# A change to a kernel

A Trainium2 kernel in raw Bass for eight cores. Each change is traced through the code before it is run; then its result is given, and at the end why.

## The inputs

From the reference program:

~~~python
kernel_name = 'mk_seq_postln_d1_jaxref_1024_cd1a77'
~~~

The reference program's inputs, by name, type and shape, before any split over the cores:

~~~text
L0_attn_x: float32 [16, 2048, 1024]
L0_attn_w_qkv: float32 [1024, 3072]
L0_attn_w_out: float32 [2048, 1024]
L0_attn_alpha: float32 [16]
L0_attn_beta: float32 [16]
L0_ffn_w_gate: int32 [3072, 1024]
L0_ffn_w_up: int32 [3072, 1024]
L0_ffn_w_down: int32 [1024, 3072]
~~~

## The kernel

This version passes the check below. Parts that the changes do not touch are left out, as marked.

~~~python
import numpy as np
import ml_dtypes
from contextlib import ExitStack
import concourse.bass as bass
import concourse.mybir as mybir
from concourse.bass_utils import run_bass_kernel_spmd
F32 = mybir.dt.float32
BF16 = mybir.dt.bfloat16
I32 = mybir.dt.int32
AF = mybir.ActivationFunctionType
OP = mybir.AluOpType
NCORE = 8
SEQ = 2
T = 2048
DM = 1024
NH = 16
ST = 512
NST = T // ST
NCH = ST // 128
NJ = DM // 128
NU = 3072 // 128
# ... lines 22 to 28 stand in the diff
S127_2 = float(np.float32(1.0) / (np.float32(127.0) * np.float32(127.0)))
INV_EPS = 1.0e6
CV = {
    "tiny": (0, 1e-18),
    "neghalf": (1, -0.5),
    "eps_ln": (2, 1e-5),
    "inv_dm": (3, 1.0 / 1024.0),
# ... lines 36 to 50 stand in the diff
DVE_PRO = ("kphi0 sk0.0 sk0.1 qphi0 dr0.0 dr0.1 kv0 sv0.0 sv0.1 stc0 nu0.0 "
           "nu0.1 of0.0 of0.1 kphi1 sk1.0 sk1.1 qphi1 dr1.0 dr1.1 kv1 sv1.0 "
           "sv1.1 stc1 nu1.0 nu1.1 of1.0 of1.1 kphi2 sk2.0 sk2.1 qphi2 dr2.0 "
# ... lines 54 to 59 stand in the diff
          "r1.2 r1.3 nmb1 kv1 sv1.0 sv1.1 qphi1 "
          "dr1.0 h0 dr1.1 h1 stc1 nu1.0 nu1.1 h2 of1.0 o0 o1 o2 o3 h3 of1.1 "
          "h4 kphi2 sk2.0 h5 sk2.1 kv2 sv2.0 h6 sv2.1 h7 qphi2 h8 dr2.0 "
          "dr2.1 h9 stc2 nu2.0 nu2.1 h10 of2.0 kphi3 h11 of2.1 sk3.0 h12 "
          "sk3.1 kv3 sv3.0 h13 sv3.1 h14 qphi3 h15 dr3.0 dr3.1 h16 stc3 "
          "nu3.0 nu3.1 h17 of3.0 h18 of3.1 h19 h20 h21 h22 h23")
PE_END = ("w0 w1 n0.0 n0.1 n1.0 n1.1 g0 g1 g2 g3 g4 g5 g6 g7 g8 g9 g10 g11 "
          "g12 g13 g14 g15 g16 g17 g18 g19 g20 g21 g22 g23 f0 f1 f2 f3")
ACT_END = ("sqa0 sqa1 s0 s1 sqb0 s2 sqb1 s3 s4 s5 s6 s7 s8 s9 s10 s11 s12 s13 "
           "s14 s15 s16 s17 s18 s19 s20 s21 s22 s23 fsq0 fsq1 fsq2 fsq3")
DVE_END = ("z0.0 z0.1 z0.2 z0.3 z1.0 z1.1 nma0 z1.2 z1.3 nma1 y0 y1 r0.0 r0.1 "
           "r0.2 r0.3 r1.0 r1.1 nmb0 r1.2 r1.3 nmb1 h0 h1 h2 h3 o0 o1 h4 o2 o3 "
           "h5 h6 h7 h8 h9 h10 h11 h12 h13 h14 h15 h16 h17 h18 h19 h20 h21 h22 "
           "h23 fr0.0 fr0.1 fnm0 fr1.0 fr1.1 fnm1 fo0 fr2.0 fr2.1 fnm2 fo1 "
           "fr3.0 fr3.1 fnm3 fo2 fo3")
# ... lines 75 to 84 stand in the diff
            if kind in FROM_NEXT:
# ... lines 86 to 91 stand in the diff
    return (0 if sg == 0 else W_STEPS + 40 * (sg - 1)) + h2 * NJ + j
def n_step(sg, h2, m):
    return W_STEPS + 40 * sg + (W_STEPS if sg + 1 < NSG else 0) + h2 * NCK + m
def ring_source(n):
    if n < W_STEPS:
        return "w", 0, n // NJ, n % NJ
    sg, r = divmod(n - W_STEPS, 40)
    if sg + 1 < NSG:
        if r < W_STEPS:
            return "w", sg + 1, r // NJ, r % NJ
        r -= W_STEPS
    return "n", sg, r // NCK, r % NCK
def g_last(m):
    return 0
# ... lines 106 to 112 stand in the diff
def gu_stored(kind, M):
    last = g_last if kind == "g" else u_last
    return M // NCK == last(M % NCK)
def is_cast(n):
    kind, sg, h2, i = ring_source(n)
    return sg == 0 if kind == "w" else sg <= d_last(h2 * NCK + i)
# ... lines 119 to 137 stand in the diff
    x_in = nc.dram_tensor("x", [SEQ, T, DM], F32, kind="ExternalInput").ap()
    wq_in = nc.dram_tensor("wq", [12, 128, 2048], F32,
                           kind="ExternalInput").ap()
    wo_in = nc.dram_tensor("wo", [W_STEPS, 128, 1024], F32,
                           kind="ExternalInput").ap()
    wg_in = nc.dram_tensor("wg", [NCK, 128, 2048], I32,
                           kind="ExternalInput").ap()
    wu_in = nc.dram_tensor("wu", [NCK, 128, 2048], I32,
# ... lines 146 to 156 left out
    wq_s = nc.dram_tensor("wq_s", [12, 128, 2048], BF16, kind="Internal").ap()
    wg_s = nc.dram_tensor("wg_s", [NCK, 128, 2048], BF16, kind="Internal").ap()
    wu_s = nc.dram_tensor("wu_s", [NCK, 128, 2048], BF16, kind="Internal").ap()
    wo_s = nc.dram_tensor("wo_s", [W_STEPS, 128, 1024], BF16,
                          kind="Internal").ap()
    wd_s = nc.dram_tensor("wd_s", [N_STEPS, 128, 1024], BF16,
# ... lines 163 to 165 left out
    def sb(name, cols, dt, parts=128):
        return e(nc.sbuf_tensor(name, [parts, cols], dt))
    cv_sb = sb("cv_sb", 8, F32)
    bones_sb = sb("bones_sb", 128, BF16)
    ident_sb = sb("ident_sb", 128, BF16)
    ones1_sb = sb("ones1_sb", 128, F32, 1)
    ab_sb = sb("ab_sb", 2 * NH, F32, 1)
    dtmp_sb = sb("dtmp_sb", 2 * NH, F32, 1)
    dbc_sb = sb("dbc_sb", 2 * NH, F32)
    dcols_sb = sb("dcols_sb", 16, F32)
    states_sb = sb("states_sb", 32, F32)
    wq_buf = sb("wq_buf", 3 * 2048, BF16)
    wg_buf = sb("wg_buf", 3 * 2048, BF16)
    wu_buf = sb("wu_buf", 3 * 2048, BF16)
    ring = sb("ring", NR * 1024, BF16)
    xT = sb("xT", NJ * ST, BF16)
    work = sb("work", NCH * DM, F32)
    ebuf = sb("ebuf", 1024, F32)
    kphi = sb("kphi", 1024, F32)
    kvb = sb("kvb", 1024, F32)
    qb = [sb(f"qb{i}", 1024, F32) for i in range(2)]
    runs = sb("runs", 8 * ST, F32)
    denr = [sb(f"denr{i}", 1024, BF16) for i in range(2)]
    denc = [sb(f"denc{i}", 1024, F32) for i in range(2)]
    concat = sb("concat", 2 * NJ * ST, BF16)
    y1T = sb("y1T", NJ * ST, BF16)
    xy = [sb(f"xy{i}", NCH * DM, BF16) for i in range(3)]
# ... lines 193 to 199 stand in the diff
    A_ps = e(nc.psum_tensor("A_ps", [128, 1024], F32))
    B_ps = e(nc.psum_tensor("B_ps", [128, 1024], F32))
    C_ps = e(nc.psum_tensor("C_ps", [128, 1024], F32))
    D_ps = e(nc.psum_tensor("D_ps", [128, 1024], F32))
    def bank(c):
        return (C_ps, D_ps)[c // 2][:, (c % 2) * 512:(c % 2) * 512 + 512]
    def w_bank(sg, h2, c):
        if sg == NSG - 1 and h2 == 1:
            return f_bank(c // 2, c % 2)
        return bank(c)
    def n_bank(sg, h2, c):
        return w_bank(sg + 1, h2, c)
# ... lines 212 to 224 stand in the diff
        return dst.ap().rearrange("p (j t) -> p j t", j=NJ)[
            :, :, c * 128:(c + 1) * 128]
    def sem(name):
        return e(nc.semaphore(name))
    s_const = sem("s_const")
    s_x0 = [sem(f"s_x0{i}") for i in range(NCH)]
    s_xbf = [sem(f"s_xbf{i}") for i in range(NSG)]
    s_xt = sem("s_xt")
    s_yt = sem("s_yt")
    s_wq = [sem(f"s_wq{i}") for i in range(3)]
# ... lines 235 to 248 stand in the diff
    p_bc = sem("p_bc")
    p_tx = sem("p_tx")
    p_ty = sem("p_ty")
    p_k = sem("p_k")
# ... lines 253 to 263 stand in the diff
    a_q = sem("a_q")
    a_ln = sem("a_ln")
    a_rc = sem("a_rc")
# ... lines 267 to 275 left out
    v_kv = sem("v_kv")
# ... lines 277 to 287 left out
    v_h = sem("v_h")
    v_r2 = sem("v_r2")
    v_o = sem("v_o")
# ... lines 291 to 297 stand in the diff
        else:
            done = c_wu if gu_cast(kind, M) else s_wu
# ... lines 300 to 317 stand in the diff
        ring_stored(eng, n_step(d_last(i), i // NCK, i % NCK))
    def x_t(sg):
        return xT if sg else y1T
    def two(ap):
        return ap.rearrange("p (o t) -> p o t", o=2)
    def q_twice(a, jj):
        return qb[a % 2][:, jj * 512:(jj + 1) * 512].rearrange(
            "p (o t) -> p o t", o=1).broadcast_to([128, 2, 512])
    def ks_runs(jj):
        return runs[:, jj * 2048 + 1024:jj * 2048 + 2048]
    def kv_runs(jj):
        return runs[:, jj * 2048:jj * 2048 + 1024]
    block = e(nc.Block())
    @block.sync
    def _(s):
        for dst, src in ((cv_sb, cv_in), (bones_sb, bones_in),
                         (ident_sb, ident_in), (ones1_sb, ones1_in), (ab_sb, ab_in)):
# ... lines 335 to 353 stand in the diff
                    in_=xy[sg % 3][:, c * DM:(c + 1) * DM].rearrange(
                        "p (j f) -> p j f", j=NJ),
                    transpose=True).then_inc(s_xt, 16)
        def y1_transpose(sg):
            for c in range(NCH):
                s.wait_ge(v_y1, sg * 4 + c + 1)
                s.wait_ge(p_u, NU * sg)
                s.dma_start(
                    out=t_cols(y1T, c),
                    in_=xy[sg % 3][:, c * DM:(c + 1) * DM].rearrange(
                        "p (j f) -> p j f", j=NJ),
                    transpose=True).then_inc(s_yt, 16)
# ... lines 366 to 422 stand in the diff
            s.dma_start(out=f_tile(i), in_=wd_s[i]).then_inc(s_wdl, 16)
        def store_last(c):
            r0 = (NST - 1) * ST + c * 128
            s.wait_ge(v_o, 4 * (NSG - 1) + c + 1)
            s.dma_start(out=out_d[SEQ - 1, r0:r0 + 128, :],
# ... lines 428 to 465 stand in the diff
    @block.gpsimd
    def _(g):
        def cast_x(sg):
            sq, st = divmod(sg, NST)
            if sg >= 3:
                g.wait_ge(v_r2, 8 * (sg - 2))
            for c in range(NCH):
                r0 = st * ST + c * 128
# ... lines 474 to 476 left out
        def cast_x0():
            for c in range(NCH):
                g.dma_start(out=xy[0][:, c * DM:(c + 1) * DM],
# ... lines 480 to 514 stand in the diff
                r0 = st * ST + c * 128
                g.wait_ge(v_o, 4 * sg + c + 1)
                g.dma_start(out=out_d[sq, r0:r0 + 128, :],
# ... lines 518 to 548 stand in the diff
                    store_out(sg - 1)
                    if sg + 2 < NSG:
                        cast_x(sg + 2)
        g.wait_ge(s_out, 64 * (NSG - 1))
    @block.tensor
    def _(t):
        t.wait_ge(v_dec, 1)
# ... lines 556 to 568 stand in the diff
        def transposes(src, c, done):
            for j in range(NJ):
                m = t.transpose(t_bank(c)[:, j, :],
                                src[:, c * DM + j * 128:c * DM + j * 128 + 128],
                                ident_sb[:])
            m.then_inc(done, 1)
        def unit(wbuf, U, ps):
            woff = (U // 2 % 3) * 2048 + U % 2 * 1024
            for ki in range(NJ):
                m = t.matmul(
                    ps[:, U % 2 * 512:U % 2 * 512 + 512],
                    wbuf[:, woff + ki * 128:woff + (ki + 1) * 128],
                    y1T[:, ki * ST:(ki + 1) * ST],
                    start=(ki == 0), stop=(ki == NJ - 1))
            return m
        for c in range(NCH):
# ... lines 585 to 617 stand in the diff
                if n_den:
                    t.wait_ge(a_ln, n_den)
                for dec in range(2):
                    m = t.matmul(B_ps[:, dec * 512:(dec + 1) * 512],
                                 bones_sb[:],
                                 denr[b][:, dec * 512:(dec + 1) * 512],
# ... lines 624 to 626 left out
            elif kind == "tx":
                t.wait_ge(s_xbf[1], 64)
                t.wait_ge(v_ex, NCH)
# ... lines 630 to 634 left out
            elif kind in ("w", "wp"):
                h2, js = a, range(NJ)
                if kind == "wp":
                    h2, js = 0, range(a, b + 1)
                elif sg == 0 and a == 0:
                    js = range(6, NJ)
                for j in js:
                    n = w_step(sg, h2, j)
                    ring_landed(t, n)
                    if h2 == 0:
                        t.wait_ge(v_of, 8 * sg + j + 1)
                    for dec in range(2):
                        kt = dec * NJ + j
                        for c in range(NCH):
                            if j == 0 and dec == 0:
                                if h2 == 1 and sg == NSG - 1:
                                    t.wait_ge(a_q, NPR * NSG)
                                    t.wait_ge(a_ln, 2 * NPR * NSG)
# ... lines 653 to 659 stand in the diff
                                    t.wait_ge(v_h, NU * sg)
                            m = t.matmul(
# ... lines 662 to 669 stand in the diff
            elif kind == "n":
                for k in range(6 * b, 6 * b + 6):
                    n = n_step(sg, a, k)
                    ring_landed(t, n)
                    for half in range(2):
                        kt = 2 * k + half
                        for c in range(NCH):
                            if kt == 0:
                                if sg == NSG - 2:
# ... lines 679 to 682 left out
                                else:
                                    t.wait_ge(v_z, 8 * (sg + 1) + 4 + c + 1)
                            m = t.matmul(
# ... lines 686 to 693 stand in the diff
                U = sg * NU + a
                M = U // 2
                if a == 0 and sg == 0:
                    t.wait_ge(a_ey, NCH)
                elif a == 0:
                    t.wait_ge(s_yt, 64 * sg)
                r_done = 8 * (sg - 1) + (4 if sg + 1 < NSG else 0) + a + 1
# ... lines 701 to 704 left out
                gu_landed(t, "g", M)
                unit(wg_buf, U, C_ps).then_inc(p_g, 1)
# ... lines 707 to 710 left out
                gu_landed(t, "u", M)
                unit(wu_buf, U, D_ps).then_inc(p_u, 1)
            elif kind == "f":
                if a == 0:
                    t.wait_ge(s_wdl, 16 * N_STEPS)
                if a < 2:
                    t.wait_ge(v_r2, 8 * (NSG - 2) + 4 + 2 * a + 2)
                elif a == 2:
                    t.wait_ge(a_sil, NU * NSG)
                for h2 in range(2):
                    for kt in range(NU):
                        if a == 0 and h2 == 0:
                            t.wait_ge(v_h, NU * sg + kt + 1)
                        m = t.matmul(
                            f_bank(a, h2),
                            hbuf[:, kt * ST + a * 128:kt * ST + a * 128 + 128],
                            f_tile(h2 * NCK + kt // 2)[
# ... lines 728 to 731 left out
    def _(s):
        s.wait_ge(s_const, 80)
        s.activation(dtmp_sb[:], ab_sb[:], AF.Sigmoid).then_inc(a_dec, 1)
        s.wait_ge(a_dec, 1)
        s.activation(dtmp_sb[:], dtmp_sb[:], AF.Relu,
# ... lines 737 to 743 stand in the diff
                s.wait_ge(p_tx, NCH + a + 1)
                s.activation(t_cols(xT, a), t_bank(a), AF.Copy).then_inc(
                    a_ex, 1)
            elif kind == "ey" and sg == 0:
# ... lines 748 to 770 stand in the diff
                    s.wait_ge(v_of, n - 1)
                s.activation(denc[b][:], B_ps[:], AF.Ln,
                             bias=cvap("tiny")).then_inc(a_ln, 1)
                s.wait_ge(a_ln, n + 1)
                s.activation(denc[b][:], denc[b][:], AF.Exp,
                             scale=-1.0).then_inc(a_rc, 1)
            elif kind in ("sqa", "sqb"):
# ... lines 778 to 798 left out
                s.activation(rs, rs, AF.Exp, scale=cvap("neghalf")).then_inc(
                    a_rsta if kind == "sqa" else a_rstb, 1)
            elif kind == "fsq":
# ... lines 802 to 815 left out
                s.activation(rs, rs, AF.Exp, scale=cvap("neghalf")).then_inc(
                    a_rstb, 1)
            elif kind == "s":
                U = sg * NU + a
                s.wait_ge(p_g, U + 1)
                if U >= 4:
                    s.wait_ge(v_h, U - 3)
                s.activation(sgb[U % 4][:],
                             C_ps[:, U % 2 * 512:U % 2 * 512 + 512], AF.Silu,
                             scale=cvap("inv127")).then_inc(a_sil, 1)
    @block.vector
    def _(v):
# ... lines 828 to 831 left out
        v.tensor_copy(dbc_sb[:], A_ps[:, 0:2 * NH]).then_inc(v_dc, 1)
        for c in range(NCH):
# ... lines 834 to 836 left out
        for dec in range(2):
            for hd in range(2):
                p0 = hd * 64
                v.tensor_copy(
                    dcols_sb[p0:p0 + 64, dec * 8:dec * 8 + 8],
                    dbc_sb[p0:p0 + 64, dec * NH:(dec + 1) * NH].rearrange(
                        "p (j h) -> p j h", h=2)[:, :, hd]).then_inc(v_dc, 1)
        v.wait_ge(v_dc, 5)
        def scans(sg, a, jj, src, dst, kd):
            j = 2 * a + jj
            for dec in range(2):
                sidx = j * 4 + kd * 2 + dec
                v.tensor_tensor_scan(
                    dst[:, dec * 512:(dec + 1) * 512],
                    dcols_sb[:, dec * 8 + j:dec * 8 + j + 1]
                    .broadcast_to([128, 512]),
                    src[:, jj * 512:(jj + 1) * 512],
# ... lines 854 to 860 stand in the diff
                v.wait_ge(a_k, idx + 1)
                v.scalar_tensor_tensor(kphi[:], ebuf[:], 1.0, kphi[:],
                                       OP.min, OP.add).then_inc(v_kphi, 1)
            elif kind == "sk":
                v.wait_ge(v_kphi, idx + 1)
                if idx:
                    v.wait_ge(v_dr, 2 * idx)
                    v.wait_ge(v_st, idx)
# ... lines 869 to 876 stand in the diff
                if idx:
                    v.wait_ge(v_of, 2 * idx)
                scans(sg, a, b, kvb, kv_runs(b), 0)
            elif kind == "qphi":
                v.wait_ge(a_q, idx + 1)
                q = qb[a % 2]
                v.scalar_tensor_tensor(q[:], ebuf[:], 1.0, q[:], OP.min,
# ... lines 884 to 891 left out
            elif kind == "stc":
                v.wait_ge(v_scan, 8 * (idx + 1))
                v.tensor_copy(
                    states_sb[:, 8 * a:8 * a + 8],
                    runs.ap().rearrange("p (n t) -> p n t", n=8)[:, :, 511]
# ... lines 897 to 902 left out
            elif kind == "of":
                v.wait_ge(v_nu, n + 1)
                v.wait_ge(a_rc, n + 1)
                v.scalar_tensor_tensor(
                    concat.ap().rearrange("p (d e t) -> p d e t", d=2,
                                          e=NJ)[:, :, 2 * a + b, :],
                    two(denc[b].ap()), INV_EPS, two(kv_runs(b)), OP.min,
                    OP.mult).then_inc(v_of, 1)
            elif kind == "z":
                if b == 0:
                    v.wait_ge(p_ring, w_step(sg, a, NJ - 1) + 1)
                    if sg == 0:
                        for c in range(NCH):
# ... lines 916 to 946 left out
            elif kind == "h":
                U = sg * NU + a
                v.wait_ge(a_sil, U + 1)
                v.wait_ge(p_u, U + 1)
                v.tensor_tensor(hbuf[:, a * ST:(a + 1) * ST],
                                D_ps[:, U % 2 * 512:U % 2 * 512 + 512],
                                sgb[U % 4][:], OP.mult).then_inc(v_h, 1)
            elif kind == "r":
                v.wait_ge(p_ring, n_step(sg, a, NCK - 1) + 1)
                v.wait_ge(v_y1, 4 * min(sg + 2, NSG))
# ... lines 957 to 1006 left out
def _prep_weights(w_qkv, w_out, w_gate, w_up, w_down):
    def tile_kmaj(w, t):
        return (w[:, t * 128:(t + 1) * 128].reshape(NJ, 128, 128)
                .transpose(1, 0, 2).reshape(128, NJ * 128))
    wq = np.empty((12, 128, 2048), dtype=np.float32)
    for pr in range(NPR):
        for t, first in enumerate((8, 0, 16)):
            for sub in range(2):
                wq[3 * pr + t][:, sub * 1024:(sub + 1) * 1024] = tile_kmaj(
                    w_qkv, first + 2 * pr + sub)
    wo = np.empty((W_STEPS, 128, 1024), dtype=np.float32)
    for h2 in range(2):
        for j in range(NJ):
            for dec in range(2):
                r0 = (dec * NJ + j) * 128
                wo[h2 * NJ + j][:, dec * 512:(dec + 1) * 512] = w_out[
                    r0:r0 + 128, h2 * 512:(h2 + 1) * 512]
# ... lines 1024 to 1026 left out
    wg = np.empty((NCK, 128, 2048), dtype=np.int32)
    wu = np.empty((NCK, 128, 2048), dtype=np.int32)
# ... lines 1029 to 1033 left out
    for h2 in range(2):
        for kt in range(NU):
            o = kt % 2 * 512
            wd[h2 * NCK + kt // 2][:, o:o + 512] = wdT[
                kt * 128:(kt + 1) * 128, h2 * 512:(h2 + 1) * 512]
# ... lines 1039 to 1052 left out
    for name, (idx, val) in CV.items():
# ... lines 1054 to 1078 left out
~~~

## The check

Each version is built for the chip and then run in the instruction-level simulator with its race detector on. The run must end, and the outputs must be finite and agree with the reference within bounds. A version can fail by a data race, a semaphore race, a deadlock, NaN or inf, wrong values, a read of memory that it has not written, or a refusal by the build. The simulator fills memory that was never written with NaN and refuses most reads of bytes that still belong to an earlier tile.

## Change 1, to the kernel above

~~~diff
--- before.py
+++ after.py
@@ -22,7 +22,9 @@
 NCK = NU // 2
 NPR = NJ // 2
 NSG = SEQ * NST
-NR = 6
+NR = 14
+NR0 = 8
+NHELD = 3
 W_STEPS = 2 * NJ
 N_STEPS = NU
 NSTEP = NSG * W_STEPS + (NSG - 1) * N_STEPS
@@ -36,15 +38,23 @@
     "inv127": (4, float(np.float32(1.0) / np.float32(127.0))),
     "neg_eps8": (5, -1e-8),
 }
-PE_PRO = ("k0 q0 v0 k1 den0.0 den0.1 q1 v1 k2 den1.0 den1.1 q2 v2 tx0 tx1 k3 "
-          "den2.0 den2.1 q3 v3 tx2 tx3 den3.0 den3.1 wp0.5")
-PE_CY = ("k0 w0 v0 w1 q0 ty0 ty1 n0.0 den0.0 n0.1 den0.1 ty2 ty3 k1 n1.0 n1.1 v1 q1 "
+PE_PRO = ("k0 q0 v0 k1 den0.0 den0.1 q1 v1 tx0 tx1 k2 tx2 tx3 den1.0 den1.1 "
+          "hk0 hv0 q2 v2 k3 hq0 den2.0 den2.1 hk1 hv1 q3 v3 hq1 den3.0 den3.1 "
+          "wp0.5")
+PE_C0 = ("w0 hk2 w1 den0.0 den0.1 hv2 ty0 ty1 ty2 ty3 hq2 g0 den1.0 g1 den1.1 "
+         "g2 g3 g4 g5 g6 g7 k3 g8 g9 g10 den2.0 g11 den2.1 g12 v3 g13 g14 q3 "
+         "g15 g16 g17 den3.0 g18 den3.1 g19 g20 g21 g22 g23")
+PE_CY = ("k0 w0 v0 w1 q0 n0.0 den0.0 n0.1 den0.1 k1 n1.0 n1.1 v1 q1 "
          "g0 g1 den1.0 g2 den1.1 g3 k2 g4 g5 v2 g6 g7 q2 g8 g9 g10 den2.0 "
          "k3 g11 den2.1 g12 v3 g13 g14 q3 g15 g16 g17 den3.0 g18 den3.1 "
          "g19 g20 g21 g22 g23")
-ACT_PRO = ("ek0 eq0 rc0.0 rc0.1 ek1 eq1 rc1.0 rc1.1 ek2 eq2 ex0 ex1 "
-           "rc2.0 rc2.1 ek3 eq3 ex2 ex3 rc3.0 rc3.1")
-ACT_CY = ("ek0 sqa0 eq0 sqa1 ey0 ey1 rc0.0 rc0.1 ey2 ey3 ek1 sqb0 eq1 sqb1 "
+ACT_PRO = ("ek0 eq0 ek1 rc0.0 rc0.1 eq1 ex0 ex1 ek2 ex2 ex3 rc1.0 rc1.1 "
+           "xk0 xv0 eq2 ek3 xq0 rc2.0 rc2.1 xk1 xv1 eq3 xq1 rc3.0 rc3.1")
+ACT_C0 = ("ek0 eq0 xk2 ek1 sqa0 sqa1 xv2 eq1 rc0.0 rc0.1 ey0 ey1 ey2 ey3 xq2 "
+          "s0 rc1.0 s1 rc1.1 s2 s3 ek2 s4 s5 s6 s7 eq2 s8 s9 s10 rc2.0 ek3 "
+          "s11 rc2.1 s12 s13 s14 eq3 s15 s16 s17 rc3.0 s18 rc3.1 "
+          "s19 s20 s21 s22 s23")
+ACT_CY = ("ek0 sqa0 eq0 sqa1 rc0.0 rc0.1 ek1 sqb0 eq1 sqb1 "
           "s0 s1 rc1.0 s2 rc1.1 s3 ek2 s4 s5 s6 s7 eq2 s8 s9 s10 rc2.0 ek3 "
           "s11 rc2.1 s12 s13 s14 eq3 s15 s16 s17 rc3.0 s18 rc3.1 "
           "s19 s20 s21 s22 s23")
@@ -54,6 +64,14 @@
            "dr2.1 kv2 sv2.0 sv2.1 stc2 nu2.0 nu2.1 of2.0 of2.1 kphi3 sk3.0 "
            "sk3.1 qphi3 dr3.0 dr3.1 kv3 sv3.0 sv3.1 stc3 nu3.0 nu3.1 of3.0 "
            "of3.1")
+DVE_C0 = ("kphi0 sk0.0 sk0.1 z0.0 z0.1 z0.2 z0.3 qphi0 dr0.0 dr0.1 kv0 "
+          "sv0.0 sv0.1 stc0 nu0.0 nu0.1 z1.0 z1.1 nma0 z1.2 z1.3 nma1 kphi1 "
+          "sk1.0 sk1.1 y0 y1 qphi1 dr1.0 dr1.1 of0.0 of0.1 kv1 sv1.0 h0 sv1.1 "
+          "h1 stc1 nu1.0 nu1.1 h2 of1.0 h3 of1.1 "
+          "h4 kphi2 sk2.0 h5 sk2.1 kv2 sv2.0 h6 sv2.1 h7 qphi2 h8 dr2.0 "
+          "dr2.1 h9 stc2 nu2.0 nu2.1 h10 of2.0 kphi3 h11 of2.1 sk3.0 h12 "
+          "sk3.1 kv3 sv3.0 h13 sv3.1 h14 qphi3 h15 dr3.0 dr3.1 h16 stc3 "
+          "nu3.0 nu3.1 h17 of3.0 h18 of3.1 h19 h20 h21 h22 h23")
 DVE_CY = ("kphi0 sk0.0 sk0.1 z0.0 z0.1 z0.2 z0.3 kv0 sv0.0 sv0.1 z1.0 z1.1 "
           "nma0 z1.2 z1.3 nma1 qphi0 dr0.0 y0 dr0.1 stc0 nu0.0 nu0.1 y1 "
           "of0.0 r0.0 r0.1 r0.2 r0.3 of0.1 kphi1 sk1.0 sk1.1 r1.0 r1.1 nmb0 "
@@ -75,10 +93,12 @@
 FROM_NEXT = ("k", "v", "q", "den", "ek", "eq", "rc", "kphi", "sk", "kv", "sv",
              "qphi", "dr", "stc", "nu", "of", "wp", "tx",
              "ex")
+HELD = ("hk", "hv", "hq", "xk", "xv", "xq")
 FROM_LAST = ("n", "r", "nmb", "sqb", "o")
-def steps(pro, cyc, end):
+def steps(pro, first, cyc, end):
     for cy in range(-1, NSG):
-        for tok in (pro if cy < 0 else cyc if cy + 1 < NSG else end).split():
+        order = pro if cy < 0 else first if cy == 0 else cyc
+        for tok in (order if cy + 1 < NSG else end).split():
             kind = tok.rstrip("0123456789.")
             nums = tok[len(kind):].split(".")
             sg = cy
@@ -86,6 +106,8 @@
                 sg = cy + 1
             elif kind in FROM_LAST:
                 sg = cy - 1
+            elif kind in HELD:
+                sg = 1
             if 0 <= sg < NSG:
                 yield kind, sg, int(nums[0]), int(nums[-1])
 def w_step(sg, h2, j):
@@ -106,7 +128,7 @@
 def u_last(m):
     return 0
 def d_last(i):
-    return 0
+    return 1 if i % 3 == 2 else 0
 def gu_cast(kind, M):
     last = g_last if kind == "g" else u_last
     return M // NCK <= last(M % NCK)
@@ -119,19 +141,31 @@
 def is_stored(n):
     kind, sg, h2, i = ring_source(n)
     return sg == (0 if kind == "w" else d_last(h2 * NCK + i))
+def ring_slot(n):
+    return n % NR0 if n < W_STEPS else (n - W_STEPS) % NR
+def ring_last(n):
+    if n < W_STEPS + NR0:
+        return n - NR0
+    return n - NR if n >= W_STEPS + NR else -1
+def ring_next(n):
+    return n + NR0 if n < W_STEPS else n + NR
 def ring_loads(n):
-    return 16 * sum(is_cast(k) == is_cast(n) for k in range(n % NR, n + 1, NR))
+    return 16 * sum(is_cast(k) == is_cast(n) and ring_slot(k) == ring_slot(n)
+                    for k in range(n + 1))
+def held(idx):
+    return NPR <= idx < NPR + NHELD
+def held_no(t, a):
+    return 3 * a + "kvq".index(t)
+def live(idx):
+    return idx - min(max(idx - NPR, 0), NHELD)
 def gu_loads(kind, M):
     return 16 * sum(gu_cast(kind, k) == gu_cast(kind, M)
                     for k in range(M % 3, M + 1, 3))
 def gu_stores(kind, M):
     return 16 * sum(gu_stored(kind, k) for k in range(M % 3, M + 1, 3))
-def store_head(n):
-    return n - n % 2 if ring_source(n)[0] == "w" else n
 def ring_stores(n):
-    n = store_head(n)
-    return 16 * sum(is_stored(k) and store_head(k) == k
-                    for k in range(n % NR, n + 1, NR))
+    return 16 * sum(is_stored(k) and ring_slot(k) == ring_slot(n)
+                    for k in range(n + 1))
 def build_nc():
     nc = bass.Bass("TRN2", target_bir_lowering=False,
                    dynamic_dma_scratch_size=8192)
@@ -193,7 +227,6 @@
     sgb = [sb(f"sgb{i}", ST, BF16) for i in range(4)]
     hbuf = sb("hbuf", NU * ST, BF16)
     junk = sb("junk", DM, BF16)
-    fbuf = sb("fbuf", 8 * 1024, BF16)
     stat = sb("stat", 48, F32)
     for name, (idx, val) in CV.items():
         nc.const_aps.register(F32, val, cv_sb[:, idx:idx + 1])
@@ -212,13 +245,23 @@
     def f_bank(c, h2):
         return (A_ps, B_ps, C_ps, D_ps)[c][:, h2 * 512:h2 * 512 + 512]
     def f_tile(i):
-        if i < 8:
-            return fbuf[:, i * 1024:i * 1024 + 1024]
-        if i < 16:
-            return runs[:, (i - 8) * 512:(i - 8) * 512 + 512].bitcast(BF16)
+        if i < 14:
+            return ring[:, i * 1024:i * 1024 + 1024]
         if i < 22:
-            return wq_buf[:, (i - 16) * 1024:(i - 16) * 1024 + 1024]
+            return runs[:, (i - 14) * 512:(i - 14) * 512 + 512].bitcast(BF16)
         return ebuf[:, (i - 22) * 512:(i - 22) * 512 + 512].bitcast(BF16)
+    def ring_at(n):
+        return ring[:, ring_slot(n) * 1024:ring_slot(n) * 1024 + 1024]
+    def wq_home(idx, t):
+        if idx == 0:
+            return ring[:, NR0 * 1024 + t * 2048:NR0 * 1024 + (t + 1) * 2048]
+        buf = wg_buf if idx == 1 else wu_buf if idx == 2 else wq_buf
+        return buf[:, t * 2048:(t + 1) * 2048]
+    def held_at(t, a):
+        o = "kvq".index(t) * 2048 + (a * 6144 if a < 2 else NR0 * 1024)
+        return (hbuf if a < 2 else ring)[:, o:o + 2048].bitcast(F32)
+    def held_bank(n):
+        return A_ps if n >= 6 else (C_ps, D_ps)[n % 2]
     def t_bank(c):
         return bank(c).bitcast(BF16).rearrange("p (j t) -> p j t", j=NJ)
     def t_cols(dst, c):
@@ -235,14 +278,14 @@
     s_wg = [sem(f"s_wg{i}") for i in range(3)]
     s_wu = [sem(f"s_wu{i}") for i in range(3)]
     s_ring = [sem(f"s_ring{i}") for i in range(NR)]
-    c_wq = [sem(f"c_wq{i}") for i in range(3)]
+    c_wq = [sem(f"c_wq{i}") for i in range(12)]
     c_wg = [sem(f"c_wg{i}") for i in range(3)]
     c_wu = [sem(f"c_wu{i}") for i in range(3)]
     c_ring = [sem(f"c_ring{i}") for i in range(NR)]
     s_out = sem("s_out")
     s_wdl = sem("s_wdl")
     s_fin = sem("s_fin")
-    st_wq = [sem(f"st_wq{i}") for i in range(3)]
+    st_wq = [sem(f"st_wq{i}") for i in range(12)]
     st_wg = [sem(f"st_wg{i}") for i in range(3)]
     st_wu = [sem(f"st_wu{i}") for i in range(3)]
     st_ring = [sem(f"st_ring{i}") for i in range(NR)]
@@ -253,11 +296,13 @@
     p_v = sem("p_v")
     p_q = sem("p_q")
     p_den = sem("p_den")
+    p_held = sem("p_held")
     p_ring = sem("p_ring")
     p_g = sem("p_g")
     p_u = sem("p_u")
     p_f = sem("p_f")
     a_ex = sem("a_ex")
+    a_held = sem("a_held")
     a_ey = sem("a_ey")
     a_dec = sem("a_dec")
     a_k = sem("a_k")
@@ -291,7 +336,7 @@
     def cvap(name, parts=128):
         return cv_sb[0:parts, CV[name][0]:CV[name][0] + 1]
     def ring_landed(eng, n):
-        eng.wait_ge((c_ring if is_cast(n) else s_ring)[n % NR], ring_loads(n))
+        eng.wait_ge((c_ring if is_cast(n) else s_ring)[ring_slot(n)], ring_loads(n))
     def gu_landed(eng, kind, M):
         if kind == "g":
             done = c_wg if gu_cast(kind, M) else s_wg
@@ -300,18 +345,20 @@
         eng.wait_ge(done[M % 3], gu_loads(kind, M))
     def wq_landed(eng, idx, t):
         if idx < NPR:
-            eng.wait_ge(c_wq[t], 16 * (idx + 1))
+            eng.wait_ge(c_wq[3 * idx + t], 16)
+        elif idx < 2 * NPR:
+            eng.wait_ge(c_wq[9 + t], 16)
         else:
-            eng.wait_ge(s_wq[t], 16 * (idx - 3))
+            eng.wait_ge(s_wq[t], 16 * (idx - 2 * NPR + 1))
     def wq_stored(eng, i):
-        eng.wait_ge(st_wq[i % 3], 16 * (i // 3 + 1))
+        eng.wait_ge(st_wq[i], 16)
     def gu_kept(eng, kind, m):
         M = (g_last(m) if kind == "g" else u_last(m)) * NCK + m
         eng.wait_ge((st_wg if kind == "g" else st_wu)[m % 3],
                     gu_stores(kind, M))
     def ring_stored(eng, n):
         if is_stored(n):
-            eng.wait_ge(st_ring[store_head(n) % NR], ring_stores(n))
+            eng.wait_ge(st_ring[ring_slot(n)], ring_stores(n))
     def wo_kept(eng, i):
         ring_stored(eng, w_step(0, i // NJ, i % NJ))
     def wd_kept(eng, i):
@@ -335,19 +382,18 @@
             s.dma_start(out=dst[:], in_=src).then_inc(s_const, 16)
         def store_wq(i):
             wq_landed(s, i // 3, i % 3)
-            s.dma_start(out=wq_s[i],
-                        in_=wq_buf[:, i % 3 * 2048:(i % 3 + 1) * 2048]).then_inc(
-                            st_wq[i % 3], 16)
-        def store_wo(n):
-            for k in (n, n + 1):
-                ring_landed(s, k)
-            s.dma_start(
-                out=wo_s[n:n + 2].rearrange("s p f -> p s f"),
-                in_=ring[:, n % NR * 1024:(n % NR + 2) * 1024].rearrange(
-                    "p (s f) -> p s f", s=2)).then_inc(st_ring[n % NR], 16)
+            s.dma_start(out=wq_s[i], in_=wq_home(i // 3, i % 3)).then_inc(
+                st_wq[i], 16)
+        def store_ring(n):
+            if n < NSTEP and is_stored(n):
+                kind, sg, h2, i = ring_source(n)
+                ring_landed(s, n)
+                s.dma_start(
+                    out=wo_s[h2 * NJ + i] if kind == "w" else wd_s[h2 * NCK + i],
+                    in_=ring_at(n)).then_inc(st_ring[ring_slot(n)], 16)
         def x_transpose(sg):
             s.wait_ge(s_xbf[sg], 64)
-            s.wait_ge(p_q, 4 * sg)
+            s.wait_ge(p_q, live(4 * sg))
             for c in range(NCH):
                 s.dma_start(
                     out=t_cols(xT, c),
@@ -366,57 +412,57 @@
         def load_wq(idx, t):
             i = 3 * (idx % NPR) + t
             wq_stored(s, i)
-            if idx == NPR:
+            if idx == 2 * NPR:
                 wq_stored(s, 9 + t)
-            s.wait_ge((p_k, p_q, p_v)[t], idx)
+            s.wait_ge((p_k, p_q, p_v)[t], live(idx))
             s.dma_start(out=wq_buf[:, t * 2048:(t + 1) * 2048],
                         in_=wq_s[i]).then_inc(s_wq[t], 16)
         def load_gu(M):
             sg, m = divmod(M, NCK)
             slot = M % 3
-            for kind, buf, src, st, used, done in (
-                    ("g", wg_buf, wg_s, st_wg, p_g, s_wg),
-                    ("u", wu_buf, wu_s, st_wu, p_u, s_wu)):
-                here = buf[:, slot * 2048:(slot + 1) * 2048]
+            for kind, buf, src, used, done in (
+                    ("g", wg_buf, wg_s, p_g, s_wg),
+                    ("u", wu_buf, wu_s, p_u, s_wu)):
                 if gu_cast(kind, M):
-                    if gu_stored(kind, M):
-                        gu_landed(s, kind, M)
-                        s.dma_start(out=src[m], in_=here).then_inc(st[slot], 16)
-                else:
-                    gu_kept(s, kind, m)
-                    if gu_stored(kind, M - 3):
-                        gu_kept(s, kind, (M - 3) % NCK)
-                    s.wait_ge(used, 2 * (M - 2))
-                    s.dma_start(out=here, in_=src[m]).then_inc(done[slot], 16)
+                    continue
+                gu_kept(s, kind, m)
+                if gu_stored(kind, M - 3):
+                    gu_kept(s, kind, (M - 3) % NCK)
+                s.wait_ge(used, 2 * (M - 2))
+                s.dma_start(out=buf[:, slot * 2048:(slot + 1) * 2048],
+                            in_=src[m]).then_inc(done[slot], 16)
+        def store_gu(kind, M):
+            if M >= NSG * NCK or not gu_stored(kind, M):
+                return
+            slot = M % 3
+            buf, dst, st = ((wg_buf, wg_s, st_wg) if kind == "g"
+                            else (wu_buf, wu_s, st_wu))
+            gu_landed(s, kind, M)
+            s.dma_start(out=dst[M % NCK],
+                        in_=buf[:, slot * 2048:(slot + 1) * 2048]).then_inc(
+                            st[slot], 16)
         def load_ring(n):
+            if n >= NSTEP or is_cast(n):
+                return
             kind, sg, h2, i = ring_source(n)
-            here = ring[:, n % NR * 1024:(n % NR + 1) * 1024]
+            i += h2 * (NJ if kind == "w" else NCK)
             if kind == "w":
-                i += h2 * NJ
-                if sg == 0:
-                    if i % 2 == 1:
-                        store_wo(n - 1)
-                    return
                 wo_kept(s, i)
             else:
-                i += h2 * NCK
-                if sg <= d_last(i):
-                    if sg == d_last(i):
-                        ring_landed(s, n)
-                        s.dma_start(out=wd_s[i], in_=here).then_inc(
-                            st_ring[n % NR], 16)
-                    return
                 wd_kept(s, i)
-            s.wait_ge(p_ring, n - NR + 1)
-            ring_stored(s, n - NR)
-            s.dma_start(out=here, in_=(wo_s if kind == "w" else wd_s)[i]
-                        ).then_inc(s_ring[n % NR], 16)
+            if ring_last(n) >= 0:
+                s.wait_ge(p_ring, ring_last(n) + 1)
+                ring_stored(s, ring_last(n))
+            else:
+                s.wait_ge(v_kv, NPR + NHELD)
+                s.wait_ge(a_q, NPR + NHELD)
+            s.dma_start(out=ring_at(n), in_=(wo_s if kind == "w" else wd_s)[i]
+                        ).then_inc(s_ring[ring_slot(n)], 16)
         def load_f(i):
-            if i == 8:
+            if i == 0:
+                s.wait_ge(p_ring, NSTEP)
+            elif i == 14:
                 s.wait_ge(v_of, 2 * NPR * NSG)
-            elif i == 16:
-                for used in (p_k, p_q, p_v):
-                    s.wait_ge(used, NPR * NSG)
             elif i == 22:
                 s.wait_ge(v_q, NPR * NSG)
             wd_kept(s, i)
@@ -428,38 +474,52 @@
                         in_=work[:, c * DM:(c + 1) * DM]).then_inc(s_fin, 16)
         for i in range(12):
             store_wq(i)
-        for t in range(3):
-            load_wq(NPR, t)
-        for n in range(0, 2 * NR, 2):
-            store_wo(n)
-        load_gu(0)
-        load_gu(1)
-        for kind, sg, a, b in steps("", PE_CY, PE_END):
+        for n in range(NR0):
+            store_ring(n)
+        for M in range(3):
+            store_gu("g", M)
+        for kind, sg, a, b in steps("", PE_C0, PE_CY, PE_END):
             if kind in ("k", "v", "q"):
                 idx = sg * NPR + a
                 if idx + 1 < NPR * NSG:
                     load_wq(idx + 1, "kqv".index(kind))
-                if sg == 1 and kind == "q" and a == 0:
-                    load_gu(2)
                 if kind == "q" and a == NPR - 1 and sg + 1 < NSG:
                     x_transpose(sg + 1)
-            elif kind == "w":
-                for j in range(6 if sg == 0 and a == 0 else 0, NJ):
-                    if w_step(sg, a, j) + NR < NSTEP:
-                        load_ring(w_step(sg, a, j) + NR)
+            elif kind == "hk":
+                for n in range(NR0, NR0 + 4):
+                    store_ring(n)
+            elif kind == "hv":
+                for n in range(NR0 + 4, 2 * NR0):
+                    store_ring(n)
+            elif kind == "w" and sg:
+                for j in range(NJ):
+                    store_ring(w_step(sg, a, j) + 6)
+                    load_ring(ring_next(w_step(sg, a, j)))
             elif kind == "n":
                 for m in range(6 * b, 6 * b + 6):
-                    if n_step(sg, a, m) + NR < NSTEP:
-                        load_ring(n_step(sg, a, m) + NR)
+                    store_ring(n_step(sg, a, m) + 6)
+                    load_ring(ring_next(n_step(sg, a, m)))
                 if a == 0 and b == 0 and sg + 1 < NSG:
                     y1_transpose(sg + 1)
             elif kind == "g" and a % 2 == 1:
-                M = sg * NCK + a // 2 + 3
+                m = a // 2
+                if sg == 0 and m == 0:
+                    store_gu("u", 0)
+                    store_gu("u", 1)
+                elif sg == 0:
+                    if m == 1:
+                        store_gu("u", 2)
+                    store_gu("g", m + 2)
+                    store_gu("u", m + 2)
+                    if m == 8:
+                        for n in range(W_STEPS, W_STEPS + NR):
+                            load_ring(n)
+                M = sg * NCK + m + 3
                 if M < NSG * NCK:
                     load_gu(M)
                 if sg == NSG - 1 and a < 16:
                     for i in range(3):
-                        load_f(a // 2 * 3 + i)
+                        load_f(m * 3 + i)
             elif kind == "f":
                 store_last(a)
         s.wait_ge(s_fin, 64)
@@ -480,35 +540,35 @@
                             in_=x_in[0, c * 128:c * 128 + 128, :]).then_inc(
                                 s_x0[c], 16)
         def cast_wq(i):
-            pr, t = divmod(i, 3)
-            if pr:
-                g.wait_ge((p_k, p_q, p_v)[t], pr)
-                wq_stored(g, i - 3)
-            g.dma_start(out=wq_buf[:, t * 2048:(t + 1) * 2048],
-                        in_=wq_in[i]).then_inc(c_wq[t], 16)
-        def cast_gu(M):
+            g.dma_start(out=wq_home(i // 3, i % 3),
+                        in_=wq_in[i]).then_inc(c_wq[i], 16)
+        def cast_gu(kind, M):
+            if M >= NSG * NCK or not gu_cast(kind, M):
+                return
             slot = M % 3
-            for kind, buf, src, used, done in (
-                    ("g", wg_buf, wg_in, p_g, c_wg),
-                    ("u", wu_buf, wu_in, p_u, c_wu)):
-                if not gu_cast(kind, M):
-                    continue
-                if M >= 3:
-                    g.wait_ge(used, 2 * (M - 2))
-                    if gu_stored(kind, M - 3):
-                        gu_kept(g, kind, (M - 3) % NCK)
-                g.dma_start(out=buf[:, slot * 2048:(slot + 1) * 2048],
-                            in_=src[M % NCK]).then_inc(done[slot], 16)
+            buf, src, used, done = ((wg_buf, wg_in, p_g, c_wg) if kind == "g"
+                                    else (wu_buf, wu_in, p_u, c_wu))
+            if M >= 3:
+                g.wait_ge(used, 2 * (M - 2))
+                if gu_stored(kind, M - 3):
+                    gu_kept(g, kind, (M - 3) % NCK)
+            else:
+                a = 1 if kind == "g" else 2
+                g.wait_ge((p_k, p_q, p_v)[M], a + 1)
+                g.wait_ge(p_held, held_no("kqv"[M], a) + 1)
+                wq_stored(g, 3 * a + M)
+            g.dma_start(out=buf[:, slot * 2048:(slot + 1) * 2048],
+                        in_=src[M % NCK]).then_inc(done[slot], 16)
         def cast_ring(n):
-            if not is_cast(n):
+            if n >= NSTEP or not is_cast(n):
                 return
             kind, sg, h2, i = ring_source(n)
-            if n >= NR:
-                g.wait_ge(p_ring, n - NR + 1)
-                ring_stored(g, n - NR)
+            if ring_last(n) >= 0:
+                g.wait_ge(p_ring, ring_last(n) + 1)
+                ring_stored(g, ring_last(n))
             src = wo_in[h2 * NJ + i] if kind == "w" else wd_in[h2 * NCK + i]
-            g.dma_start(out=ring[:, n % NR * 1024:(n % NR + 1) * 1024],
-                        in_=src).then_inc(c_ring[n % NR], 16)
+            g.dma_start(out=ring_at(n), in_=src).then_inc(
+                c_ring[ring_slot(n)], 16)
         def store_out(sg):
             sq, st = divmod(sg, NST)
             for c in range(NCH):
@@ -518,31 +578,30 @@
                             in_=work[:, c * DM:(c + 1) * DM]).then_inc(
                                 s_out, 16)
         cast_x0()
-        for i in range(6):
+        for i in range(3):
             cast_wq(i)
         cast_x(1)
-        for i in range(6, 9):
+        for i in range(3, 12):
             cast_wq(i)
-        for n in range(NR):
+        for n in range(NR0):
             cast_ring(n)
-        for i in range(9, 12):
-            cast_wq(i)
-        for M in range(3):
-            cast_gu(M)
-        for n in range(NR, 2 * NR):
+        for M in (0, 2, 1):
+            cast_gu("g", M)
+        for n in range(NR0, NR0 + 6):
             cast_ring(n)
-        for kind, sg, a, b in steps("", PE_CY, PE_END):
-            if kind == "w":
+        for kind, sg, a, b in steps("", PE_C0, PE_CY, PE_END):
+            if kind in ("hk", "hv", "hq"):
+                cast_gu("u", "kqv".index(kind[1]))
+            elif kind == "w":
                 for j in range(6 if sg == 0 and a == 0 else 0, NJ):
-                    cast_ring(w_step(sg, a, j) + NR)
+                    cast_ring(ring_next(w_step(sg, a, j)))
             elif kind == "n":
                 for m in range(6 * b, 6 * b + 6):
-                    if n_step(sg, a, m) + NR < NSTEP:
-                        cast_ring(n_step(sg, a, m) + NR)
+                    cast_ring(ring_next(n_step(sg, a, m)))
             elif kind == "g" and a % 2 == 1:
                 M = sg * NCK + a // 2 + 3
-                if M < NSG * NCK:
-                    cast_gu(M)
+                cast_gu("g", M)
+                cast_gu("u", M)
                 if sg == 0 and a == 5:
                     cast_x(2)
                 if sg and a == 3:
@@ -556,13 +615,13 @@
         t.wait_ge(s_const, 80)
         t.matmul(A_ps[:, 0:2 * NH], ones1_sb[:], dtmp_sb[:], start=True,
                  stop=True).then_inc(p_bc, 1)
-        def qkv_group(sg, slot, ps):
+        def qkv_group(sg, wts, ps):
             for sub in range(2):
-                woff = slot * 2048 + sub * 1024
+                woff = sub * 1024
                 for ki in range(NJ):
                     m = t.matmul(
                         ps[:, sub * 512:sub * 512 + 512],
-                        wq_buf[:, woff + ki * 128:woff + (ki + 1) * 128],
+                        wts[:, woff + ki * 128:woff + (ki + 1) * 128],
                         x_t(sg)[:, ki * ST:(ki + 1) * ST],
                         start=(ki == 0), stop=(ki == NJ - 1))
             return m
@@ -585,33 +644,46 @@
             t.wait_ge(s_x0[c], 16)
             transposes(xy[0], c, p_tx)
         n_kv = n_den = 0
-        for kind, sg, a, b in steps(PE_PRO, PE_CY, PE_END):
+        for kind, sg, a, b in steps(PE_PRO, PE_C0, PE_CY, PE_END):
             idx = sg * NPR + a
             if kind == "k":
                 if a == 0 and sg == 0:
                     t.wait_ge(v_ex, NCH)
-                elif a == 0 and sg == 1:
-                    t.wait_ge(a_ex, NCH)
                 elif a == 0:
                     t.wait_ge(s_xt, 64 * (sg - 1))
                 if idx == 0:
                     t.wait_ge(v_dc, 1)
+                elif idx == NPR + NHELD:
+                    t.wait_ge(a_held, 3 * NHELD)
                 else:
                     t.wait_ge(a_q, idx)
                 wq_landed(t, idx, 0)
-                qkv_group(sg, 0, A_ps).then_inc(p_k, 1)
+                qkv_group(sg, wq_home(idx, 0), A_ps).then_inc(p_k, 1)
             elif kind == "v":
-                if idx:
-                    t.wait_ge(v_kv, idx)
+                if n_kv:
+                    t.wait_ge(v_kv, n_kv)
                 if n_den:
                     t.wait_ge(a_ln, n_den)
                 wq_landed(t, idx, 2)
-                qkv_group(sg, 2, B_ps).then_inc(p_v, 1)
-                n_kv += 1
+                qkv_group(sg, wq_home(idx, 2), B_ps).then_inc(p_v, 1)
+                n_kv = idx + 1
             elif kind == "q":
                 t.wait_ge(a_k, idx + 1)
                 wq_landed(t, idx, 1)
-                qkv_group(sg, 1, A_ps).then_inc(p_q, 1)
+                qkv_group(sg, wq_home(idx, 1), A_ps).then_inc(p_q, 1)
+            elif kind in ("hk", "hv", "hq"):
+                n = held_no(kind[1], a)
+                if n < 2:
+                    t.wait_ge(a_ex, NCH)
+                elif n < 6:
+                    t.wait_ge(a_held, n - 1)
+                elif n == 6:
+                    t.wait_ge(a_q, NPR)
+                else:
+                    t.wait_ge(a_held, n)
+                wq_landed(t, a, "kqv".index(kind[1]))
+                qkv_group(sg, wq_home(a, "kqv".index(kind[1])),
+                          held_bank(n)).then_inc(p_held, 1)
             elif kind == "den":
                 t.wait_ge(v_dr, 2 * idx + b + 1)
                 t.wait_ge(v_kv, n_kv)
@@ -653,7 +725,7 @@
                                 elif h2 == 1:
                                     t.wait_ge(v_z, 8 * sg + c + 1)
                                 elif sg == 0 and c == 0:
-                                    t.wait_ge(a_ex, NCH)
+                                    t.wait_ge(a_held, 6)
                                 elif sg and c == 0:
                                     t.wait_ge(a_sil, NU * sg)
                                 elif sg and c == 2:
@@ -662,8 +734,7 @@
                                 w_bank(sg, h2, c),
                                 concat[:, kt * ST + c * 128:
                                        kt * ST + (c + 1) * 128],
-                                ring[:, (n % NR) * 1024 + dec * 512:
-                                     (n % NR) * 1024 + dec * 512 + 512],
+                                ring_at(n)[:, dec * 512:dec * 512 + 512],
                                 start=(j == 0 and dec == 0),
                                 stop=(j == NJ - 1 and dec == 1))
                     m.then_inc(p_ring, 1)
@@ -686,8 +757,7 @@
                                 n_bank(sg, a, c),
                                 hbuf[:, kt * ST + c * 128:
                                      kt * ST + (c + 1) * 128],
-                                ring[:, (n % NR) * 1024 + half * 512:
-                                     (n % NR) * 1024 + half * 512 + 512],
+                                ring_at(n)[:, half * 512:half * 512 + 512],
                                 start=(kt == 0), stop=(kt == NU - 1))
                     m.then_inc(p_ring, 1)
             elif kind == "g":
@@ -737,7 +807,7 @@
                      bias=cvap("neg_eps8", 1)).then_inc(a_dec, 1)
         s.activation(ebuf[0:1, 0:2 * NH], ab_sb[:], AF.Exp).then_inc(a_dec, 1)
         n_sq = n_lnv = 0
-        for kind, sg, a, b in steps(ACT_PRO, ACT_CY, ACT_END):
+        for kind, sg, a, b in steps(ACT_PRO, ACT_C0, ACT_CY, ACT_END):
             idx = sg * NPR + a
             n = 2 * idx + b
             if kind == "ex":
@@ -748,23 +818,39 @@
                 s.wait_ge(p_ty, a + 1)
                 s.activation(t_cols(y1T, a), t_bank(a), AF.Copy).then_inc(
                     a_ey, 1)
+            elif kind in ("xk", "xv", "xq"):
+                n = held_no(kind[1], a)
+                s.wait_ge(p_held, n + 1)
+                if n >= 6:
+                    for i in range(3):
+                        wq_stored(s, i)
+                s.activation(held_at(kind[1], a), held_bank(n)[:],
+                             AF.Copy).then_inc(a_held, 1)
             elif kind == "ek":
-                s.wait_ge(p_k, idx + 1)
+                if held(idx):
+                    s.wait_ge(a_held, held_no("k", a) + 1)
+                else:
+                    s.wait_ge(p_k, live(idx) + 1)
+                k_from = held_at("k", a) if held(idx) else A_ps[:]
                 if idx:
                     s.wait_ge(v_q, idx)
                 else:
                     s.wait_ge(a_dec, 3)
-                s.activation(ebuf[:], A_ps[:], AF.Exp)
+                s.activation(ebuf[:], k_from, AF.Exp)
                 if idx:
                     s.wait_ge(v_kv, idx)
-                s.activation(kphi[:], A_ps[:], AF.Relu).then_inc(a_k, 1)
+                s.activation(kphi[:], k_from, AF.Relu).then_inc(a_k, 1)
             elif kind == "eq":
-                s.wait_ge(p_q, idx + 1)
+                if held(idx):
+                    s.wait_ge(a_held, held_no("q", a) + 1)
+                else:
+                    s.wait_ge(p_q, live(idx) + 1)
+                q_from = held_at("q", a) if held(idx) else A_ps[:]
                 s.wait_ge(v_kphi, idx + 1)
-                s.activation(ebuf[:], A_ps[:], AF.Exp)
+                s.activation(ebuf[:], q_from, AF.Exp)
                 if idx > 1:
                     s.wait_ge(v_nu, 2 * (idx - 1))
-                s.activation(qb[a % 2][:], A_ps[:], AF.Relu).then_inc(a_q, 1)
+                s.activation(qb[a % 2][:], q_from, AF.Relu).then_inc(a_q, 1)
             elif kind == "rc":
                 s.wait_ge(p_den, n + 1)
                 if n > 1:
@@ -854,7 +940,7 @@
                     0.0 if sg % NST == 0 else states_sb[:, sidx:sidx + 1],
                     OP.mult, OP.add).then_inc(v_scan, 1)
         n_add = 0
-        for kind, sg, a, b in steps(DVE_PRO, DVE_CY, DVE_END):
+        for kind, sg, a, b in steps(DVE_PRO, DVE_C0, DVE_CY, DVE_END):
             idx = sg * NPR + a
             n = 2 * idx + b
             if kind == "kphi":
@@ -869,8 +955,12 @@
                 scans(sg, a, b, kphi, ks_runs(b), 1)
             elif kind == "kv":
                 v.wait_ge(v_kphi, idx + 1)
-                v.wait_ge(p_v, idx + 1)
-                v.tensor_tensor(kvb[:], kphi[:], B_ps[:],
+                if held(idx):
+                    v.wait_ge(a_held, held_no("v", a) + 1)
+                else:
+                    v.wait_ge(p_v, live(idx) + 1)
+                v.tensor_tensor(kvb[:], kphi[:],
+                                held_at("v", a) if held(idx) else B_ps[:],
                                 OP.mult).then_inc(v_kv, 1)
             elif kind == "sv":
                 v.wait_ge(v_kv, idx + 1)
~~~

### Trace

1. Hunks in order.
- Constants: NR goes from 6 to 14; NR0=8 and NHELD=3 are new.
- Schedules: new PE_PRO, ACT_PRO, PE_C0, ACT_C0, DVE_C0; `ty`/`ey` leave the CY strings; `steps` gains `first`; HELD tokens map to sg 1.
- Ring arithmetic: `d_last`, `ring_slot`, `ring_last`, `ring_next`, `ring_loads`, `ring_stores`, `held`, `held_no`, `live`.
- SBUF: fbuf is removed and ring is larger; `f_tile`, `wq_home`, `held_at` and `held_bank` place data in ring, wg_buf, wu_buf and hbuf, and in banks A, C and D.
- Semaphores: c_wq and st_wq become 12 each; p_held and a_held are new; `wq_landed` and `wq_stored` change.
- Sync queue: store_wq, store_ring, load_wq, load_gu, store_gu, load_ring, load_f, and the loop.
- GpSimd queue: cast_wq, cast_gu, cast_ring, and the loop.
- PE: `qkv_group` takes an AP; hk/hv/hq are new; the waits of k, v and w change.
- ACT: xk/xv/xq are new; ek and eq read held data. DVE: kv reads held data.

2. Space. fbuf drops 8*1024*2 = 16384 bytes and ring grows 8*1024*2 = 16384 bytes. The net is zero.

3. Do the held regions fit? `held_at` with a=0,1 uses hbuf columns 0..12287, and hbuf has 24*512 = 12288. For a=2 it uses ring 8192..14335, and ring has 14*1024 = 14336. `bitcast(F32)` on 2048 bf16 gives the 1024 columns of a two-bank PSUM tensor. Shapes agree.

4. Ring slots. n=0..15 use n%8; n=16..23 use slots 0..7 with ring_last = 8..15, the same slots; n=24..29 use slots 8..13 with ring_last = -1, guarded by `s.wait_ge(v_kv, NPR + NHELD)` and a_q >= 7; n=30 takes slot 0 after n=16. Steps 24..29 are no one's ring_next, but `for n in range(W_STEPS, W_STEPS + NR)` at g17 loads them. Stores run at n+6 from 22 onward, so the first n step, 32, is covered. Closed.

5. live(): live(7)=4, live(8)=5. p_k reaches 4 in the prologue and 5 after C0's k3, so `live(idx) + 1` at idx 7 is 5. Weights for idx 7 are still in wq_buf (c_wq[9+t] at 16), and load_wq(8) waits p_k >= 5. The counts hold.

6. Does h0 overwrite held data? DVE_C0 puts h0 after kv1, qphi1 and sv1.0. qphi1 waits a_q >= 6, so ACT has read k1 and q1; sv1.0 waits v_kv >= 6, so kv1 has read v1. Closed by those waits.

7. Prologue progress, PE against ACT. k1 waits a_q 1 (eq0). q1 waits a_k 2 (ek1, placed before rc0.0, needing qphi0 and kv0). v1 waits a_ln 2 (rc0.1). k2 waits a_q 2 (eq1, which needs kphi1 after of0.1, hence rc0.1, already issued). hk0 waits a_ex 4; hq0 waits a_held 1. hk1 and hv1 wait a_held 2 and 3; xq0, the third, stands before rc2.0 and needs only p_held 3. v3 waits a_ln 6, and rc2.1 precedes xk1. hq1 waits a_held 4. wp0.5 waits a_held 6, and xq1 precedes rc3.0. In this phase each den pair is followed on ACT by its rc pair with no unserved x token in between. The prologue runs through.

8. Cycle 0, PE: `w0 hk2 w1 den0.0 den0.1 hv2 ...`. w0 does j=6,7 and p_ring reaches 8. hk2 is n = held_no("k",2) = 6, waits a_q 4, writes A_ps and brings p_held to 7. w1 waits v_z per chunk; z0.0..z0.3 on DVE need only p_ring 8 among the printed waits. p_ring reaches 16.

9. Cycle 0, ACT: `ek0 eq0 xk2 ek1 sqa0 sqa1 xv2 eq1 rc0.0 rc0.1`. ek0 has a_held 1, v_q 4 and v_kv 4. eq0 needs kphi0. xk2 waits p_held 7, served by hk2, plus three st_wq stores. ek1 needs v_q 5 and v_kv 5; qphi0 and kv0 come on DVE after z0.3, so these are served. sqa0 and sqa1 follow z1, which needs p_ring 16. So ACT can reach xv2.

10. What does xv2 need? n = held_no("v",2) = 7, and the code is `s.wait_ge(p_held, n + 1)`, so p_held >= 8. Only hv2 makes it 8, and hv2 stands after den0.1 on PE. Can den0.1 run? Its code waits v_dr and v_kv n_kv, then `if n_den:` / `t.wait_ge(a_ln, n_den)`. The line that advances n_den lies among left-out lines; the printed v branch waits `a_ln, n_den` before overwriting B_ps, so n_den is the number of den groups issued. After eight prologue groups den0.0 waits a_ln 8, already met by rc3.1. Then n_den is 9, and den0.1 waits a_ln >= 9.

11. Who makes a_ln 9? Only the Ln of rc0.0 for sg 1, n = 2*4+0 = 8: `s.activation(denc[b][:], B_ps[:], AF.Ln, ...).then_inc(a_ln, 1)`. On ACT that comes after xv2 and eq1. The wait is also real in data terms: both den groups write all of B_ps (`dec * 512` for dec 0 and 1), so den0.1 cannot start before rc0.0 has read it.

12. Is there an escape? The Trainium skill, in its PSUM page, calls the ScalarE queue strict FIFO, and its TensorE page says matmuls start and complete in program order. ACT holds at xv2 for p_held 8; PE holds at den0.1 for a_ln 9; hv2 is behind den0.1 and rc0.0 is behind xv2. No other engine increments p_held or a_ln. The cycle is closed whatever the timing. Compare the prologue: den1.0 and den1.1 precede hk0, while ACT has rc1.0 rc1.1 before xk0, so the orders agree there. In C0 they cross.

13. Remaining places, briefly. cast_gu for g slots 0..2 waits p_held 4, 5, 6 and the stores of wq 3..5; for u it waits the a=2 groups. x_transpose(2) waits p_q 5, behind every sg 1 reader of xT. hk2 on A_ps waits a_q 4, so eq3 has drained it; w0's C and D banks wait a_held 6. xk2's write over the first weights in ring follows hq0 on PE and wq_stored 0..2. No unordered access was found before the stop.

14. Weighing. Storage moves and counts hold where printed. The certain fault is the crossed order `den0.0 den0.1 hv2` against `xv2 eq1 rc0.0` in the first cycle: PE and ACT wait on each other for ever, and DVE, Sync and GpSimd stall behind them. The single unseen link is the n_den update, which the v branch's wait pins down; were that guard missing, B_ps would be raced instead. The forecast is a deadlock.

Verdict before the run: it deadlocks (chance of passing: 4 in 100).

### Result

The version deadlocked.

~~~text
DeadlockException: Deadlock detected!
simulate(): machine quiescent with 5 timeline(s) still parked — deadlock:
  Core 0: PE waits for ACT, ACT waits for PE.
  Core 0: PE is stuck at I-2805 (EventSemaphore, just before kernel.py:693): a_ln (Sem223) is 8 and must be >= 9. ACT I-11428 (Activation, kernel.py:858) would add 1, but comes 12 instructions after I-11416, where ACT is stuck; 55 more instructions would add to it.
  Core 0: ACT is stuck at I-11416 (EventSemaphore, just after kernel.py:885): p_held (Sem212) is 7 and must be >= 8. PE I-2825 (Matmult, kernel.py:622) would add 1, but comes 20 instructions after I-2805, where PE is stuck; 1 more instruction would add to it.
  Core 0: SP is stuck at I-115 (EventSemaphore, just before kernel.py:441): c_wu1 (Sem154) is 0 and must be >= 16. PL I-1964 (DMACopy, kernel.py:560) would add 16, but comes 6 instructions after I-1958, where PL is stuck; 3 more instructions would add to it.
  Core 0: PL is stuck at I-1958 (EventSemaphore, just before kernel.py:560): p_held (Sem212) is 7 and must be >= 8. PE I-2825 (Matmult, kernel.py:622) would add 1, but comes 20 instructions after I-2805, where PE is stuck; 1 more instruction would add to it.
  Core 0: DVE is stuck at I-13118 (EventSemaphore, just before kernel.py:973): a_q (Sem222) is 5 and must be >= 6. ACT I-11425 (Activation, kernel.py:853) would add 1, but comes 9 instructions after I-11416, where ACT is stuck; 26 more instructions would add to it.
~~~

## Trying a fix

Step 11 found it: PE at I-2805 lacks a_ln 9, due from rc0.0 behind ACT's xv2, which lacks PE's p_held 8. Moving xv2 behind rc0.1 restores the prologue's den-rc-held order and leaves the PE, Sync and GpSimd orders alone.

~~~diff
--- before.py
+++ after.py
@@ -51,5 +51,5 @@
 ACT_PRO = ("ek0 eq0 ek1 rc0.0 rc0.1 eq1 ex0 ex1 ek2 ex2 ex3 rc1.0 rc1.1 "
            "xk0 xv0 eq2 ek3 xq0 rc2.0 rc2.1 xk1 xv1 eq3 xq1 rc3.0 rc3.1")
-ACT_C0 = ("ek0 eq0 xk2 ek1 sqa0 sqa1 xv2 eq1 rc0.0 rc0.1 ey0 ey1 ey2 ey3 xq2 "
+ACT_C0 = ("ek0 eq0 xk2 ek1 sqa0 sqa1 eq1 rc0.0 rc0.1 xv2 ey0 ey1 ey2 ey3 xq2 "
           "s0 rc1.0 s1 rc1.1 s2 s3 ek2 s4 s5 s6 s7 eq2 s8 s9 s10 rc2.0 ek3 "
           "s11 rc2.1 s12 s13 s14 eq3 s15 s16 s17 rc3.0 s18 rc3.1 "
~~~

ACT reaches rc0.0 through ek1 and kphi1, neither of which needs hv2; den0.1 then runs, hv2 needs only a_held 7, and xv2 precedes hq2's wait for 8. The copies keep their order, so every a_held count holds, and kv2 reads the held v later. The risk is a second fault in later cycles, in ring slots or stores, that the stop concealed; the printed waits there agree. Chance of passing: 84 in 100.

The patched version passed the check.

The pass confirms that the order `eq1 rc0.0 rc0.1 xv2` frees both queues and that the check finds no second fault behind the stop; it was not run on a chip. The patch cures the fault and keeps the held groups. It gives up no possible order between the two: with hv2 behind den0.1 on PE, xv2 could never run ahead of rc0.0. The forecast's "hv2 needs only a_held 7" is false: `wq_landed` also waits for c_wq[8].

## Why change 1 failed

Each queue executes its waits in program order, so two in-order engines must place the hand-offs between them in compatible order. Before the change ACT_CY had `ey0 ey1 rc0.0 rc0.1 ey2 ey3` against PE_CY's `ty0 ty1 n0.0 den0.0 n0.1 den0.1 ty2 ty3`, and no held tokens existed to cross them. A chip would hang too, since the two waits cannot be met on any timing.

The trace in hindsight. Steps 10 to 12 decided it and hold.

Step 13's "p_held 4, 5, 6" for g slots 0..2 is right only in the order of the casts (0, 2, 1). Slot by slot the code gives 4, 6, 5, since slot 1 held q and slot 2 held v; the verdict does not rest on it.

Step 10 rested on the left-out n_den update, which the run's message confirms.

To carry over. When tokens are inserted into hand-written per-engine orders, list each pair of hand-offs between two in-order engines and check that both queues place them in a compatible order, in each new schedule string separately.
